# A change to a kernel

A Trainium2 kernel in Tile for eight cores. Each change is traced through the code before it is run; then its result is given, and at the end why.

## The kernel

This version passes the check below.

~~~python
import numpy as np
import ml_dtypes
import concourse.bass as bass
import concourse.tile as tile
from concourse import mybir
BF = mybir.dt.bfloat16
F32 = mybir.dt.float32
ACT = mybir.ActivationFunctionType
ALU = mybir.AluOpType
ENG = mybir.EngineType
GROUPS = [list(range(8))]
def input_shard_spec():
    ab = ("core_a", "core_b")
    abh = ("core_a", "core_b", "hbm")
    return {
        "L0_attn_dt_bias": (abh,),
        "L0_attn_A_log": (abh,),
        "L0_attn_D": (abh,),
        "L0_attn_norm_w": (abh,),
        "L0_attn_out_proj_w": (None, abh),
        "L0_ffn_w1": ("hbm", ab),
        "L0_ffn_w1_scale": ("hbm", ab),
        "L0_ffn_w3": ("hbm", ab),
        "L0_ffn_w3_scale": ("hbm", ab),
        "L0_ffn_w2": (ab, "hbm"),
        "L0_ffn_w2_scale": (ab, "hbm"),
    }
def kernel(tc, ins, outs):
    from contextlib import ExitStack
    nc = tc.nc
    V, S, PE, G, SY = nc.vector, nc.scalar, nc.tensor, nc.gpsimd, nc.sync
    x = ins["L0_attn_x"].rearrange("b (z p) d -> p (b z) d", p=128)
    w_in = ins["L0_attn_in_proj_w"]
    out = outs[0]
    es = ExitStack()
    with es:
        cst = es.enter_context(tc.tile_pool(name="cst", bufs=1))
        wk = es.enter_context(tc.tile_pool(name="wk", bufs=2))
        dr = es.enter_context(tc.tile_pool(name="dr", bufs=1, space=bass.MemoryType.DRAM))
        ps = es.enter_context(tc.tile_pool(name="ps", bufs=1, space=bass.MemoryType.PSUM))
        es.enter_context(tc.manual_schedule(engines={ENG.Activation, ENG.PE, ENG.DVE, ENG.Pool}))
        cnt = {}
        def mm(shape, dt, name):
            return ps.tile(shape, dt, name=name, tag="mm", bufs=5)
        pid = nc.partition_id()
        idn = np.zeros((128, 192), dtype=np.float32)
        idn[:, 0:128] = np.eye(128)
        idn[0:64, 128:192] = np.eye(64)
        idn[64:128, 128:192] = np.eye(64)
        ident_d = nc.inline_tensor(idn.astype(ml_dtypes.bfloat16), name="ident_c")
        cm = np.zeros((128, 896), dtype=np.float32)
        cm[:, 0:128] = np.triu(np.ones((128, 128)))
        cm[0, 128:192] = 1
        cm[1, 192:256] = 1
        for r in range(8):
            for p in range(16):
                for t in range(6):
                    cm[16 * r + p, 256 + 96 * t + 16 * t + p] = 1
                for t in range(2):
                    cm[16 * r + p, 832 + 32 * t + 16 * t + p] = 1
        cm_d = nc.inline_tensor(cm.astype(ml_dtypes.bfloat16), name="cm_c")
        idf_d = nc.inline_tensor(np.eye(16, dtype=np.float32), name="idf_c")
        xa = cst.tile([128, 8, 512], BF, name="xa")
        SY.dma_start(out=xa[:, 0:2, :], in_=x[:, 0:2, :])
        idt = cst.tile([128, 192], BF, name="idt")
        G.dma_start(out=idt[:], in_=ident_d[:, :])
        ident, ident2 = idt[:, 0:128], idt[:, 128:192]
        wn = cst.tile([128, 18, 512], BF, name="wn")
        S.dma_start(out=wn[:, 0:2, :], in_=w_in[16384:18432].rearrange("(n g p) d -> g p n d", n=2, g=8)[bass.ds(pid, 1)].rearrange("g p n d -> (g p) n d"))
        wn_dt = cst.tile([16, 512], BF, name="wn_dt")
        S.dma_start(out=wn_dt[:], in_=w_in[bass.ds(pid * 16 + 18432, 16), :])
        SY.dma_start(out=xa[:, 2:4, :], in_=x[:, 2:4, :])
        cwr = cst.tile([64, 128, 4], BF, name="cwr")
        cwd = ins["L0_attn_conv_w"].rearrange("(n p) o k -> n p (o k)", p=128)
        cwh = ins["L0_attn_conv_w"].rearrange("(j a p) o k -> j a p (o k)", a=2, p=128)
        for a in range(2):
            S.dma_start(out=cwr[32 * a : 32 * a + 1], in_=cwd[bass.ds(pid + (64 + 8 * a), 1), :, :])
            S.dma_start(out=cwr[32 * a + 1 : 32 * a + 5], in_=cwh[bass.ds(pid * 4, 4), a])
        rows = cst.tile([20, 128], BF, name="rows")
        V.memset(rows[:], 0.0)
        cb = ins["L0_attn_conv_b"]
        G.dma_start(out=rows[8:10, :], in_=cb[8192:10240].rearrange("(a g q) -> g a q", a=2, g=8)[bass.ds(pid, 1)].rearrange("g a q -> (g a) q"))
        G.dma_start(out=rows[10:18, :], in_=cb.rearrange("(n p) -> n p", p=128)[bass.ds(pid * 8, 8), :])
        for i, nm in enumerate(("dt_bias", "A_log")):
            G.dma_start(out=rows[18 + i : 19 + i, 0:16], in_=ins[f"L0_attn_{nm}"].rearrange("(o h) -> o h", o=1))
        G.dma_start(out=rows[0:8, :], in_=ins["L0_attn_norm_w"].rearrange("(n p) -> n p", p=128))
        def ld_w(t0, n, base):
            SY.dma_start(out=wn[:, t0 : t0 + n, :], in_=w_in[bass.ds(pid * 1024 + base, 128 * n), :].rearrange("(n p) d -> p n d", p=128))
        ld_w(2, 2, 8192)
        ld_w(4, 2, 8192 + 256)
        ld_w(6, 2, 8192 + 512)
        ld_w(8, 2, 8192 + 768)
        ld_w(10, 4, 0)
        ld_w(14, 4, 512)
        cmt = cst.tile([128, 896], BF, name="cmt")
        SY.dma_start(out=cmt[:], in_=cm_d[:, :])
        SY.dma_start(out=xa[:, 4:8, :], in_=x[:, 4:8, :])
        d28 = cst.tile([2, 8], BF, name="d28")
        SY.dma_start(out=d28[:], in_=ins["L0_attn_D"].rearrange("(c h) -> h c", h=2))
        idf = cst.tile([16, 16], F32, name="idf")
        SY.dma_start(out=idf[:], in_=idf_d[:, :])
        nhalf = cst.tile([128, 1], F32, name="nhalf")
        G.memset(nhalf[:], -0.5)
        zer = cst.tile([128, 256], BF, name="zer")
        V.memset(zer[:], 1.0)
        ones = cst.tile([128, 1], BF, name="ones")
        G.memset(ones[:], 1.0)
        hps = [cst.tile([128, 2, 260], BF, name=f"hp{i}") for i in range(5)]
        for t in hps:
            G.memset(t[:, :, 0:4], 0.0)
        wdtT = cst.tile([128, 4, 16], BF, name="wdtT")
        def rsqrt_eps(dst, src, mul):
            n, p = dst.shape[1], dst.shape[0]
            tmp = wk.tile([128, 8], F32, name="rs_tmp", bufs=3)
            V.tensor_scalar(out=tmp[0:p, 0:n], in0=src, scalar1=mul, scalar2=1e-5, op0=ALU.mult, op1=ALU.add)
            G.tensor_tensor(out=dst, in0=tmp[0:p, 0:n], in1=nhalf[0:p, 0:1].to_broadcast([p, n]), op=ALU.pow)
        xnT, lnst = {}, {}
        def stat_z(b, z):
            if z == 0:
                lnst[b] = (wk.tile([128, 2, 2], F32, name="mv"), wk.tile([128, 2], F32, name="ln_rs"))
            mv, rs = lnst[b]
            st = wk.tile([128, 6], F32, name="bn_st")
            V.bn_stats(out=st[:], in_=xa[:, 2 * b + z, :])
            V.bn_aggr(out=mv[:, z, :], in_=st[:])
            if z == 1:
                rsqrt_eps(rs[:], mv[:, :, 1], 1.0)
        def ln_stat(b):
            stat_z(b, 0)
            stat_z(b, 1)
        xns = {}
        def ln_n(b):
            mv, rs = lnst[b]
            xns[b] = []
            for z in range(2):
                xn = wk.tile([128, 512], BF, name="xn")
                V.tensor_scalar(out=xn[:], in0=xa[:, 2 * b + z, :], scalar1=mv[:, z, 0:1], scalar2=rs[:, z : z + 1], op0=ALU.subtract, op1=ALU.mult)
                xns[b].append(xn)
        def ln_t(b):
            xT = wk.tile([128, 4, 256], BF, name="xT", bufs=3)
            pt = mm([128, 4, 256], BF, "ptx")
            for z in range(2):
                for k in range(4):
                    PE.transpose(pt[:, k, 128 * z : 128 * z + 128], xns[b][z][:, 128 * k : 128 * k + 128], ident)
            if b % 2:
                S.copy(out=xT[:], in_=pt[:])
            else:
                V.tensor_copy(out=xT[:], in_=pt[:])
            xnT[b] = xT
        WT = cst.tile([128, 4, 2304], BF, name="WT")
        def wtrans(e2, eng):
            pt = mm([128, 4, 256], BF, "ptw")
            for k in range(4):
                for e in range(2):
                    if e2 < 5:
                        o_ = pt[:, k, :].rearrange("p (e a q) -> p a e q", e=2, a=2)[:, e]
                    else:
                        o_ = pt[:, k, 128 * e : 128 * e + 128]
                    PE.transpose(o_, wn[:, 2 * e2 + e, 128 * k : 128 * k + 128], ident)
            if eng is S:
                S.copy(out=WT[:, :, 256 * e2 : 256 * e2 + 256], in_=pt[:])
            else:
                V.tensor_copy(out=WT[:, :, 256 * e2 : 256 * e2 + 256], in_=pt[:])
        warm = mm([128, 256], F32, "warm")
        for i in range(30):
            PE.matmul(warm[:], lhsT=zer[:, 0:128], rhs=zer[:], start=True, stop=True)
        stat_z(0, 0)
        stat_z(0, 1)
        stat_z(1, 0)
        ln_n(0)
        stat_z(1, 1)
        ln_t(0)
        wtrans(0, S)
        ptd = mm([128, 4, 16], BF, "ptd")
        for k in range(4):
            PE.transpose(ptd[:, k, :], wn_dt[:, 128 * k : 128 * k + 128], idt[0:16, 0:16])
        V.tensor_copy(out=wdtT[:], in_=ptd[:])
        wtrans(1, V)
        ptr = mm([128, 68], BF, "ptr")
        for k in range(4):
            for a in range(2):
                for e in range(2):
                    c0 = 20 + 12 * k + 6 * e
                    PE.transpose(ptr[64 * a : 64 * a + 64, c0 : c0 + 5], cwr[32 * a : 32 * a + 5, 64 * e : 64 * e + 64, k], idt[32 * a : 32 * a + 5, 32 * a : 32 * a + 5])
        PE.transpose(ptr[:, 0:20], rows[:], idt[0:20, 0:20])
        par = cst.tile([128, 68], F32, name="par")
        V.tensor_copy(out=par[:, 0:20], in_=ptr[:, 0:20])
        V.tensor_copy(out=par[:, 20:68].rearrange("p (n j) -> p n j", j=6)[:, :, 0:5], in_=ptr[:, 20:68].rearrange("p (n j) -> p n j", j=6)[:, :, 0:5])
        dgw = cst.tile([128, 10, 4, 64], BF, name="dgw")
        def mk_dgw(c):
            V.tensor_tensor(out=dgw[:, c], in0=ident2.unsqueeze(1).to_broadcast([128, 4, 64]),
                            in1=par[:, 20 + 6 * (c % 2) + c // 2 : 68 : 12].unsqueeze(2).to_broadcast([128, 4, 64]), op=ALU.mult)
        Acol = cst.tile([16, 1], F32, name="Acol")
        S.activation(Acol[:], par[0:16, 19:20], ACT.Exp)
        V.tensor_scalar(out=Acol[:], in0=Acol[:], scalar1=-1.0, scalar2=None, op0=ALU.mult)
        tri = cmt[:, 0:128]
        dtts, asums, Acs, ads, ALs = {}, {}, {}, {}, {}
        def dt_mm(b):
            pd = mm([16, 256], F32, "pd")
            for k in range(4):
                PE.matmul(pd[:], lhsT=wdtT[:, k, :], rhs=xnT[b][:, k, :], start=(k == 0), stop=(k == 3))
            dt_ = wk.tile([16, 256], F32, name="dt_", bufs=2)
            S.activation(dt_[:], pd[:], ACT.Softplus, bias=par[0:16, 18:19])
            Acs[b] = dt_
        def dt_a(b):
            dt_ = Acs[b]
            V.tensor_scalar(out=dt_[:], in0=dt_[:], scalar1=0.0, scalar2=100.0, op0=ALU.max, op1=ALU.min)
            dtb = wk.tile([16, 256], BF, name="dtb", bufs=2)
            V.tensor_copy(out=dtb[:], in_=dt_[:])
            V.tensor_scalar(out=dt_[:], in0=dt_[:], scalar1=Acol[:, 0:1], scalar2=None, op0=ALU.mult)
            Ac = wk.tile([16, 256], F32, name="Ac", bufs=2)
            V.tensor_tensor_scan(out=Ac[:], data0=zer[0:16, :], data1=dt_[:], initial=0.0, op0=ALU.mult, op1=ALU.add)
            ad = dr.tile([16, 256], F32, name=f"ad{b}")
            SY.dma_start(out=ad[:], in_=Ac[:])
            ads[b] = ad
            Acs[b] = (dtb, Ac)
        def dt_b(b):
            dtb, Ac = Acs[b]
            pdt = mm([128, 2, 16], BF, "pdt")
            pas = mm([128, 2, 16], F32, "pas")
            for tb in range(2):
                PE.transpose(pdt[:, tb, :], dtb[:, 128 * tb : 128 * tb + 128], idt[0:16, 0:16])
            for tb in range(2):
                PE.transpose(pas[:, tb, :], Ac[:, 128 * tb : 128 * tb + 128], idf[:])
            dtt = wk.tile([128, 2, 16], BF, name="dtt")
            V.tensor_copy(out=dtt[:], in_=pdt[:])
            dtts[b] = dtt
            asum = wk.tile([128, 2, 16], F32, name="asum")
            V.tensor_copy(out=asum[:], in_=pas[:])
            asums[b] = asum
        def al_dma(b):
            ALs[b] = []
            for q in range(2):
                al = cst.tile([128, 8, 256], F32, name=f"AL{q}_{b}", tag=f"AL{q}")
                SY.dma_start(out=al[:], in_=ads[b][8 * q : 8 * q + 8, :].partition_broadcast(128))
                ALs[b].append(al)
        hsTs, sgs, xchs = {}, {}, {}
        hpb = {}
        def proj(b, c0):
            pp = mm([128, 2, 256], F32, "pp")
            for i in range(2):
                c = c0 + i
                for k in range(4):
                    PE.matmul(pp[:, i, :], lhsT=WT[:, k, 128 * c : 128 * c + 128], rhs=xnT[b][:, k, :], start=(k == 0 and i == 0), stop=(k == 3), skip_group_check=True)
            return pp
        def a_proj(b, j):
            pp = proj(b, 2 * j)
            hp = hps[cnt.setdefault("hp", 0) % 5]
            cnt["hp"] += 1
            hpb[j] = hp
            if b == 0 and j % 2 == 0:
                V.tensor_copy(out=hp[:, :, 4:260], in_=pp[:])
            else:
                S.copy(out=hp[:, :, 4:260], in_=pp[:])
        def a_conv(b, js):
            hsT = hsTs[b]
            pcs = [ps.tile([128, 2, 256], F32, name=f"pc{a}", tag=f"pc{a}", bufs=1) for a in range(2)]
            for i, j in enumerate(js):
                for k in range(4):
                    for e in range(2):
                        for a in range(2):
                            PE.matmul(pcs[a][64 * e : 64 * e + 64, i, :], lhsT=dgw[64 * a : 64 * a + 64, 2 * j + e, k, :],
                                      rhs=hpb[j][64 * a : 64 * a + 64, e, 1 + k : 257 + k], start=(k == 0 and i == 0), stop=(k == 3), skip_group_check=True)
            for i, j in enumerate(js):
                for a in range(2):
                    c = 2 * j + a
                    S.activation(hsT[:, c, :], pcs[a][:, i, :], ACT.Silu, bias=par[:, 8 + c : 9 + c])
        def g_tile(b, j):
            pp = proj(b, 10 + 2 * j)
            S.activation(sgs[b][:, 2 * j : 2 * j + 2, :], pp[:], ACT.Silu)
        def xch_half(b, z):
            if z == 0:
                xchs[b] = wk.tile([128, 2, 16, 64], BF, name="xch", bufs=2)
            xch = xchs[b]
            pt = mm([128, 16, 64], BF, "ptx2")
            ptf = pt[:].rearrange("p h d -> p (h d)")
            for c in range(8):
                PE.transpose(ptf[:, 128 * c : 128 * c + 128], hsTs[b][:, 2 + c, 128 * z : 128 * z + 128], ident)
            V.tensor_tensor(out=xch[:, z], in0=pt[:], in1=dtts[b][:, z, :].unsqueeze(2).to_broadcast([128, 16, 64]), op=ALU.mult)
        def a_thunks(b):
            hsTs[b] = wk.tile([128, 10, 256], BF, name="hsT")
            sgs[b] = wk.tile([128, 8, 256], BF, name="sg")
            d = {f"P{j}": (lambda j=j: a_proj(b, j)) for j in range(5)}
            d.update(C01=lambda: a_conv(b, (0, 1)), C23=lambda: a_conv(b, (2, 3)), C4=lambda: a_conv(b, (4,)))
            d.update({f"G{j}": (lambda j=j: g_tile(b, j)) for j in range(4)})
            d.update({f"X{z}": (lambda z=z: xch_half(b, z)) for z in range(2)})
            return d
        def go(d, names):
            for n_ in names.split():
                d[n_]()
        A = {0: a_thunks(0)}
        a0 = A[0]
        mk_dgw(0)
        mk_dgw(1)
        dt_mm(0)
        go(a0, "P0")
        wtrans(2, S)
        mk_dgw(2)
        mk_dgw(3)
        go(a0, "P1")
        ln_n(1)
        dt_a(0)
        wtrans(3, V)
        go(a0, "P2")
        ln_t(1)
        go(a0, "C01")
        dt_b(0)
        al_dma(0)
        dt_mm(1)
        wtrans(4, S)
        mk_dgw(4)
        mk_dgw(5)
        go(a0, "P3")
        wtrans(5, V)
        mk_dgw(6)
        mk_dgw(7)
        go(a0, "P4")
        dt_a(1)
        go(a0, "C23")
        wtrans(6, S)
        mk_dgw(8)
        mk_dgw(9)
        go(a0, "G0")
        wtrans(7, V)
        go(a0, "G1 C4")
        wtrans(8, S)
        dt_b(1)
        go(a0, "G2 G3")
        won = cst.tile([128, 4, 1024], BF, name="won")
        SY.dma_start(out=won[:], in_=ins["L0_attn_out_proj_w"].rearrange("(n p) i -> p n i", p=128))
        w1a = cst.tile([128, 4, 128], BF, name="w1a")
        w1b = cst.tile([128, 3, 128], BF, name="w1b")
        w3n = cst.tile([128, 7, 128], BF, name="w3n")
        w2n = cst.tile([128, 7, 128], BF, name="w2n")
        w1v = ins["L0_ffn_w1"].rearrange("(n p) d -> p n d", p=128)
        SY.dma_start(out=w1a[:], in_=w1v[:, 0:4, :])
        SY.dma_start(out=w1b[:], in_=w1v[:, 4:7, :])
        SY.dma_start(out=w3n[:], in_=ins["L0_ffn_w3"].rearrange("(n p) d -> p n d", p=128))
        SY.dma_start(out=w2n[:], in_=ins["L0_ffn_w2"].rearrange("o (n f) -> o n f", n=7))
        scl = cst.tile([128, 3, 7], BF, name="scl")
        for i, nm in enumerate(("w1", "w3", "w2")):
            SY.dma_start(out=scl[:, i, :], in_=ins[f"L0_ffn_{nm}_scale"].rearrange("a b -> (a b)").partition_broadcast(128))
        NT, T0 = (6, 2), (0, 6)
        xo = [cst.tile([16 * NT[h], 512], BF, name=f"xo{h}") for h in range(2)]
        xr = ins["L0_attn_x"].rearrange("b (z r p) d -> (b z) r p d", z=2, r=8)
        for t in range(8):
            h, u = (0, t) if t < 6 else (1, t - 6)
            SY.dma_start(out=xo[h][16 * u : 16 * u + 16, :], in_=xr[t, bass.ds(pid, 1), :, :].rearrange("r p d -> (r p) d"))
        pdc = mm([128, 8], F32, "pdc")
        PE.matmul(pdc[:], lhsT=cmt[0:2, 128:256], rhs=d28[:], start=True, stop=True)
        dcol = cst.tile([128, 8], F32, name="dcol")
        V.tensor_copy(out=dcol[:], in_=pdc[:])
        dgD = cst.tile([128, 8, 128], BF, name="dgD")
        WoT = cst.tile([128, 8, 512], BF, name="WoT")
        F3 = cst.tile([128, 8, 896], BF, name="F3")
        F2X = cst.tile([128, 7168], BF, name="F2X", tag="wn")
        F2 = F2X[:, 0:7168].rearrange("p (r f) -> p r f", r=8)
        fl = lambda t: t[:].rearrange("p j f -> p (j f)")
        def prep_wo(c):
            pt = mm([128, 512], BF, "pto")
            for o in range(4):
                PE.transpose(pt[:, 128 * o : 128 * o + 128], won[:, o, 128 * c : 128 * c + 128], ident)
            if c >= 6:
                S.activation(WoT[:, c, :], pt[:], ACT.Copy, scale=par[:, c : c + 1])
            else:
                V.tensor_scalar(out=WoT[:, c, :], in0=pt[:], scalar1=par[:, c : c + 1], scalar2=None, op0=ALU.mult)
        def prep_dgd(c0, c1):
            for c in range(c0, c1):
                G.tensor_scalar(out=dgD[:, c, :], in0=ident, scalar1=dcol[:, c : c + 1], scalar2=None, op0=ALU.mult)
        def prep_t(i):
            pt = mm([128, 7, 128], BF, "ptf")
            srcs = ((w1a, 0, 4), (w1b, 4, 7)) if i == 0 else (((w3n, w2n)[i - 1], 0, 7),)
            for t, j0, j1 in srcs:
                for j in range(j0, j1):
                    PE.transpose(pt[:, j, :], t[:, j - j0, :], ident)
            for t, j0, j1 in srcs:
                V.tensor_tensor(out=t[:], in0=pt[:, j0:j1, :], in1=scl[:, i, j0:j1].unsqueeze(2).to_broadcast([128, j1 - j0, 128]), op=ALU.mult)
        F1 = []
        def gather(*pairs):
            with tc.collective(replica_groups=GROUPS, shared_outs=[p[0] for p in pairs], sems=1) as cc:
                (recv,) = cc.sems
                n = sum(cc.remote_dma_broadcast_einops(d_, fl(t), remote_sem=recv, repeat="R p f -> S p R f") for d_, t in pairs)
                cc.wait_inc(recv, n, acquire=[p[0] for p in pairs])
        def prep_f32():
            gather((F3[:], w3n), (F2, w2n))
        def prep_f1():
            F1.append(cst.tile([128, 8, 512], BF, name="F1a", tag="xa"))
            F1.append(cst.tile([128, 8, 384], BF, name="F1b", tag="won"))
            gather((F1[0][:], w1a), (F1[1][:], w1b))
        M0s, M1s = {}, {}
        def e_thunks(b):
            hsT = hsTs[b]
            d = {}
            cb0 = wk.tile([128, 256], BF, name="cb0")
            cb1 = wk.tile([128, 128], BF, name="cb1")
            M0 = [wk.tile([128, 8, 256], BF, name="M0", bufs=2) for _ in range(2)]
            M1 = [wk.tile([128, 8, 128], BF, name="M1", bufs=2) for _ in range(2)]
            M0s[b], M1s[b] = M0, M1
            asum = asums[b]
            Ds = {}
            def cb():
                pcb = mm([128, 384], F32, "pcb")
                PE.matmul(pcb[:, 0:256], lhsT=hsT[:, 0, 0:128], rhs=hsT[:, 1, :], start=True, stop=True, skip_group_check=True)
                PE.matmul(pcb[:, 256:384], lhsT=hsT[:, 0, 128:256], rhs=hsT[:, 1, 128:256], start=False, stop=True, skip_group_check=True)
                V.tensor_tensor(out=cb0[:, 0:128], in0=pcb[:, 0:128], in1=tri, op=ALU.mult)
                V.tensor_copy(out=cb0[:, 128:256], in_=pcb[:, 128:256])
                V.tensor_tensor(out=cb1[:], in0=pcb[:, 256:384], in1=tri, op=ALU.mult)
            def sub(u):
                if u > 5:
                    return
                q, i = divmod(u, 3)
                l0, sb = (0 if i == 0 else 128), (1 if i == 2 else 0)
                if u == 4 and b == 3:
                    dw = cst.tile([128, 2, 8, 128], F32, name="dw", tag="WT")
                    Ds[4], Ds[5] = dw[:, 0], dw[:, 1]
                elif not (u == 5 and b == 3):
                    Ds[u] = wk.tile([128, 8, 128], F32, name="Dt", bufs=4)
                D = Ds[u]
                G.tensor_tensor(out=D[:], in0=ALs[b][q][:, :, l0 : l0 + 128],
                                in1=asum[:, sb, 8 * q : 8 * q + 8].unsqueeze(2).to_broadcast([128, 8, 128]), op=ALU.subtract)
            def mul(o_, c_, w):
                V.tensor_tensor(out=o_, in0=o_, in1=c_.unsqueeze(1).to_broadcast([128, 8, w]), op=ALU.mult)
            def clamp(u):
                V.tensor_scalar(out=Ds[u][:], in0=Ds[u][:], scalar1=0.0, scalar2=None, op0=ALU.min)
            def e_(u):
                q, i = divmod(u, 3)
                o_ = (M0[q][:, :, 0:128], M0[q][:, :, 128:256], M1[q][:])[i]
                S.activation(o_, Ds[u][:], ACT.Exp)
                if b < 3:
                    sub(u + 4)
            d["CB"] = cb
            d.update({f"D{u}": (lambda u=u: sub(u)) for u in range(6)})
            d.update({f"K{u}": (lambda u=u: clamp(u)) for u in (0, 2, 3, 5)})
            for q in range(2):
                d[f"M0{q}"] = lambda q=q: mul(M0[q][:], cb0[:], 256)
                d[f"M1{q}"] = lambda q=q: mul(M1[q][:], cb1[:], 128)
            d.update({f"E{u}": (lambda u=u: e_(u)) for u in range(6)})
            return d
        yrs = {}
        def y_thunks(b):
            hsT, sg, xch = hsTs[b], sgs[b], xchs[b]
            M0, M1 = M0s[b], M1s[b]
            g = sg
            pss = ps.tile([128, 2], F32, name="pss", tag="pss", bufs=1)
            def ss_mm(cp, g2):
                for i in range(2):
                    c = 2 * cp + i
                    for tb in range(2):
                        PE.matmul(pss[:, tb : tb + 1], lhsT=g2[:, i, 128 * tb : 128 * tb + 128], rhs=ones[:], start=(c == 0 and tb == 0), stop=(c == 7), skip_group_check=True)
            g2s = {}
            def y_(cp):
                py = ps.tile([128, 2, 256], F32, name="py", tag=f"pc{cp % 2}", bufs=1)
                pe_d = b >= 2
                for i in range(2 if pe_d else 0):
                    c = 2 * cp + i
                    for hh in range(2):
                        PE.matmul(py[64 * hh : 64 * hh + 64, i, :], lhsT=dgD[:, c, 64 * hh : 64 * hh + 64], rhs=hsT[:, 2 + c, :], start=(i == 0), stop=False, skip_group_check=True)
                for i in range(2):
                    c = 2 * cp + i
                    for hh in range(2):
                        h = 2 * c + hh
                        PE.matmul(py[64 * hh : 64 * hh + 64, i, :], lhsT=xch[:, 0, h, :], rhs=M0[h // 8][:, h % 8, :], start=(not pe_d and i == 0), stop=False, skip_group_check=True)
                    for hh in range(2):
                        h = 2 * c + hh
                        PE.matmul(py[64 * hh : 64 * hh + 64, i, 128:256], lhsT=xch[:, 1, h, :], rhs=M1[h // 8][:, h % 8, :], start=False, stop=(i == 1), skip_group_check=True)
                gc = g[:, 2 * cp : 2 * cp + 2, :]
                if pe_d:
                    V.tensor_tensor(out=gc, in0=py[:], in1=sg[:, 2 * cp : 2 * cp + 2, :], op=ALU.mult)
                else:
                    yd = wk.tile([128, 2, 256], BF, name="yd", bufs=1)
                    for i in range(2):
                        c = 2 * cp + i
                        V.scalar_tensor_tensor(out=yd[:, i, :], in0=hsT[:, 2 + c, :], scalar=dcol[:, c : c + 1], in1=py[:, i, :], op0=ALU.mult, op1=ALU.add)
                    V.tensor_tensor(out=gc, in0=yd[:], in1=sg[:, 2 * cp : 2 * cp + 2, :], op=ALU.mult)
                g2 = wk.tile([128, 2, 256], BF, name="g2", bufs=2)
                V.tensor_tensor(out=g2[:], in0=gc, in1=gc, op=ALU.mult)
                g2s[cp] = g2
            ysend = wk.tile([128, 2, 512], BF, name="ysend", bufs=1)
            rstd = wk.tile([128, 2], F32, name="rstd")
            def s_(cp):
                ss_mm(cp, g2s[cp])
                if cp == 3:
                    rsqrt_eps(rstd[:], pss[:], 1.0 / 1024.0)
            def o_(tb):
                po = mm([128, 512], F32, "po")
                for c in range(8):
                    PE.matmul(po[:], lhsT=g[:, c, 128 * tb : 128 * tb + 128], rhs=WoT[:, c, :], start=(c == 0), stop=(c == 7))
                pos[tb] = po
            def v_(tb):
                V.tensor_scalar(out=ysend[:, tb, :], in0=pos[tb][:], scalar1=rstd[:, tb : tb + 1], scalar2=None, op0=ALU.mult)
            def send():
                yrt = cst.tile([128, 2, 512], BF, name=f"yr{b}")
                yr = yrt[:]
                with tc.collective(replica_groups=GROUPS, shared_outs=[yr], sems=1) as cc:
                    (recv,) = cc.sems
                    inc = cc.remote_dma_broadcast_einops(
                        yr.rearrange("q z f -> q (z f)").rearrange_multi_partition("(R p) f -> R p f", R=8),
                        ysend[:].rearrange("q z f -> q (z f)").rearrange_multi_partition("(S p) f -> S p f", S=8),
                        remote_sem=recv, rearrange="R S p f -> S R p f")
                    cc.wait_inc(recv, inc, acquire=[yr])
                yrs[b] = yr
            d = {f"Y{i}": (lambda i=i: y_(i)) for i in range(4)}
            d.update({f"S{i}": (lambda i=i: s_(i)) for i in range(4)})
            pos = {}
            d.update({f"O{i}": (lambda i=i: o_(i)) for i in range(2)})
            d.update({f"V{i}": (lambda i=i: v_(i)) for i in range(2)})
            d["SEND"] = send
            return d
        osl = out.rearrange("b (z r p) d -> (b z) p r d", z=2, r=8)
        def ffn_gen(part):
            nt = NT[part]
            T = 16 * nt
            px = mm([T, 512], F32, "px")
            PE.matmul(px[:], lhsT=idt[0:T, 0:T], rhs=xo[part][:], start=True, stop=False)
            for u in range(nt):
                t = T0[part] + u
                c0 = 256 + 96 * u if part == 0 else 832 + 32 * u
                PE.matmul(px[:], lhsT=cmt[:, c0 : c0 + T], rhs=yrs[t // 2][:, t % 2, :], start=False, stop=(u == nt - 1))
            st = wk.tile([128, 6], F32, name="bn_st")
            V.bn_stats(out=st[0:T], in_=px[:])
            mv = wk.tile([128, 2], F32, name="mv2")
            V.bn_aggr(out=mv[0:T], in_=st[0:T])
            rs = wk.tile([128, 2], F32, name="ln_rs")
            rsqrt_eps(rs[0:T, 0:1], mv[0:T, 1:2], 1.0)
            x2 = cst.tile([128, 512], F32, name="x2a", tag="AL1") if part == 0 else wk.tile([128, 512], F32, name="x2b", bufs=1)
            V.tensor_copy(out=x2[0:T], in_=px[:])
            yield
            xn = wk.tile([128, 512], BF, name="xn")
            V.tensor_scalar(out=xn[0:T], in0=x2[0:T], scalar1=mv[0:T, 0:1], scalar2=rs[0:T, 0:1], op0=ALU.subtract, op1=ALU.mult)
            yield
            ptx = mm([128, 4, T], BF, "ptx")
            for k in range(4):
                PE.transpose(ptx[:, k, :], xn[0:T, 128 * k : 128 * k + 128], idt[0:T, 0:T])
            x2T = wk.tile([128, 4, T], BF, name=f"x2T{part}", bufs=1)
            V.tensor_copy(out=x2T[:], in_=ptx[:])
            yield
            hT = wk.tile([128, 14, T], BF, name=f"hT{part}", tag=f"hT{part % 2}", bufs=1)
            for (a0, a1) in (((0, 5), (5, 10), (10, 14)), ((0, 7), (7, 14)))[part]:
                n = a1 - a0
                pg = mm([128, n, T], F32, "pg")
                pu = mm([128, n, T], F32, "pu")
                for p_ in (pg, pu):
                    for j in range(n):
                        fh, fj = divmod(a0 + j, 7)
                        for k in range(4):
                            if p_ is pu:
                                lw = F3[:, 2 * k + fh, 128 * fj : 128 * fj + 128]
                            elif fj < 4:
                                lw = F1[0][:, 2 * k + fh, 128 * fj : 128 * fj + 128]
                            else:
                                lw = F1[1][:, 2 * k + fh, 128 * (fj - 4) : 128 * (fj - 4) + 128]
                            PE.matmul(p_[:, j, :], lhsT=lw, rhs=x2T[:, k, :], start=(j == 0 and k == 0), stop=(k == 3), skip_group_check=True)
                sgl = wk.tile([128, 512], BF, name="sgl")
                sv = sgl[:, 0 : n * T].rearrange("p (n t) -> p n t", n=n)
                S.activation(sv, pg[:], ACT.Silu)
                V.tensor_tensor(out=hT[:, a0:a1, :], in0=pu[:], in1=sv, op=ALU.mult)
                yield
            om = cst.tile([T, 512], BF, name=f"om{part}", tag=("wn_dt", "cwr")[part % 2])
            pf = mm([128, 4, T], F32, "pf")
            for o in range(4):
                for fb in range(14):
                    PE.matmul(pf[:, o, :], lhsT=F2[:, 2 * o + fb // 7, 128 * (fb % 7) : 128 * (fb % 7) + 128], rhs=hT[:, fb, :], start=(o == 0 and fb == 0), stop=(fb == 13), skip_group_check=True)
            yT = wk.tile([128, 4, T], BF, name=f"yT{part}", bufs=1)
            V.tensor_copy(out=yT[:], in_=pf[:])
            yield
            pfo = mm([T, 512], F32, "pfo")
            for o in range(4):
                PE.matmul(pfo[:, 128 * o : 128 * o + 128], lhsT=yT[:, o, :], rhs=ident, start=(o == 0), stop=True, skip_group_check=True)
            V.tensor_tensor(out=om[:], in0=pfo[:], in1=x2[0:T], op=ALU.add)
            oall = cst.tile([T, 8, 512], BF, name=f"oall{part}", tag=("WT", "AL0")[part])
            with tc.collective(replica_groups=GROUPS, shared_outs=[oall[:]], sems=1) as cc:
                (recv,) = cc.sems
                inc = cc.remote_dma_broadcast_einops(oall[:], om[:], remote_sem=recv, repeat="R p f -> S p R f")
                cc.wait_inc(recv, inc, acquire=[oall[:]])
            for u in range(nt):
                SY.dma_start(out=osl[T0[part] + u], in_=oall[16 * u : 16 * u + 16, :, :])
            yield
        def seq(names, *ds):
            for n_ in names.split():
                for d in ds:
                    if n_ in d:
                        d[n_]()
                        break
                else:
                    raise KeyError(n_)
        wo = {f"W{c}": (lambda c=c: prep_wo(c)) for c in range(8)}
        wo.update({f"F{i}": (lambda i=i: prep_t(i)) for i in range(3)})
        E = {}
        A[1] = a_thunks(1)
        E[0] = e_thunks(0)
        misc = {"L2": lambda: ln_stat(2), "L3": lambda: ln_stat(3), "N2": lambda: ln_n(2), "N3": lambda: ln_n(3), "T2": lambda: ln_t(2), "T3": lambda: ln_t(3)}
        seq("D0 D1 D2 L2 D3 CB P0 K0 X0 E0 P1 X1 N2 E1 K2 P2 W0 E2 P3 K3 M00 T2 W1 E3 W2 K5 P4 E4 L3 M10 W3 E5", misc, {k_: a0[k_] for k_ in ("X0", "X1")}, E[0], A[1], wo)
        al_dma(1)
        E[1] = e_thunks(1)
        seq("C01 W4 G0 N3 CB W5 C23 D0 G1 D1 T3 D2", A[1], E[1], wo, misc)
        seq("M01 M11", E[0])
        seq("K0 G2 F1 C4 D3 F2 G3 X0 K2 X1 K3", A[1], E[1], wo, misc)
        prep_f32()
        dt_mm(2)
        dt_mm(3)
        ffn = [ffn_gen(p) for p in range(2)]
        def nx(p, n=1):
            for _ in range(n):
                next(ffn[p], None)
        for b in (1, 2):
            A[b + 1] = a_thunks(b + 1)
            ex = dict(wo)
            ex["AL"] = lambda: al_dma(b + 1)
            ex["DG0"] = lambda: prep_dgd(0, 4)
            ex["DG1"] = lambda: prep_dgd(4, 8)
            ex["A2"] = lambda: dt_a(2)
            seq("Y0 E0 P0 Y1 A2 E1 P1 AL DG0 Y2 S0 W6 E2 P2 M00 Y3 S1 W7 E3 P3 K5 M10 E4 P4 O0 S2 S3 V0 E5 O1 V1 SEND" if b == 1 else
                "Y0 E0 P0 Y1 E1 P1 AL DG1 Y2 S0 E2 P2 M00 Y3 S1 E3 P3 K5 M10 E4 P4 O0 S2 S3 V0 E5 O1 V1 SEND", A[b + 1], E[b], y_thunks(b - 1), ex)
            if b == 1:
                dt_a(3)
                dt_b(2)
            E[b + 1] = e_thunks(b + 1)
            go(A[b + 1], "C01")
            go(E[b], "M01 M11")
            if b == 1:
                seq("D0 D1 G0 CB C23 D2 D3 K0 F0 G1 C4 G2", A[2], E[2], wo)
                dt_b(3)
                seq("K2 G3 X0 K3 X1", A[2], E[2], wo)
                prep_f1()
            else:
                seq("D0 D1 G0 CB C23 D2 D3 K0 G1 C4 G2 K2 G3 D4 D5 X0 K3 X1", A[3], E[3])
        seq("E0 Y0 E1 Y1 E2 Y2 S0 E3 M00 Y3 S1 K5 E4 S2 O0 S3 M10 E5 V0 M01 O1 V1 SEND M11", E[3], y_thunks(2))
        Y3 = y_thunks(3)
        go(Y3, "Y0 Y1 Y2 S0 Y3 S1 S2")
        nx(0)
        go(Y3, "S3 O0 V0")
        nx(0)
        go(Y3, "O1 V1 SEND")
        nx(0, 3)
        nx(1)
        nx(0, 2)
        nx(1, 1)
        nx(0, 9)
        nx(1, 9)
~~~

## The check

Each version is built for the chip and then run in the instruction-level simulator with its race detector on. The run must end, and the outputs must be finite and agree with the reference within bounds. A version can fail by a data race, a semaphore race, a deadlock, NaN or inf, wrong values, a read of memory that it has not written, or a refusal by the build. The simulator fills memory that was never written with NaN and refuses most reads of bytes that still belong to an earlier tile. Tile gives a tile its slot at its first write; tiles of one tag take their slots in the order in which the code first writes them, while other ready work may be reordered; a deadlock over slots is found when the kernel is built.

## Change 1, to the kernel above

~~~diff
--- before.py
+++ after.py
@@ -392,11 +392,18 @@
             d = {}
             cb0 = wk.tile([128, 256], BF, name="cb0")
             cb1 = wk.tile([128, 128], BF, name="cb1")
-            M0 = [wk.tile([128, 8, 256], BF, name="M0", bufs=2) for _ in range(2)]
-            M1 = [wk.tile([128, 8, 128], BF, name="M1", bufs=2) for _ in range(2)]
+            if b == 3:
+                big = cst.tile([128, 4, 8, 256], BF, name="big", tag="WT")
+                M0 = [big[:, 2 + q] for q in range(2)]
+                M1 = [wk.tile([128, 8, 128], BF, name="M1l", tag="xT", bufs=3) for q in range(2)]
+            else:
+                M0 = [wk.tile([128, 8, 256], BF, name="M0", bufs=2) for _ in range(2)]
+                M1 = [wk.tile([128, 8, 128], BF, name="M1", bufs=2) for _ in range(2)]
             M0s[b], M1s[b] = M0, M1
             asum = asums[b]
             Ds = {}
+            if b == 3:
+                wide = big[:, 0:2].bitcast(F32)
             def cb():
                 pcb = mm([128, 384], F32, "pcb")
                 PE.matmul(pcb[:, 0:256], lhsT=hsT[:, 0, 0:128], rhs=hsT[:, 1, :], start=True, stop=True, skip_group_check=True)
@@ -409,10 +416,9 @@
                     return
                 q, i = divmod(u, 3)
                 l0, sb = (0 if i == 0 else 128), (1 if i == 2 else 0)
-                if u == 4 and b == 3:
-                    dw = cst.tile([128, 2, 8, 128], F32, name="dw", tag="WT")
-                    Ds[4], Ds[5] = dw[:, 0], dw[:, 1]
-                elif not (u == 5 and b == 3):
+                if u >= 4 and b == 3:
+                    Ds[u] = wide[:, u - 4]
+                else:
                     Ds[u] = wk.tile([128, 8, 128], F32, name="Dt", bufs=4)
                 D = Ds[u]
                 G.tensor_tensor(out=D[:], in0=ALs[b][q][:, :, l0 : l0 + 128],
@@ -480,12 +486,15 @@
                 ss_mm(cp, g2s[cp])
                 if cp == 3:
                     rsqrt_eps(rstd[:], pss[:], 1.0 / 1024.0)
-            def o_(tb):
-                po = mm([128, 512], F32, "po")
-                for c in range(8):
-                    PE.matmul(po[:], lhsT=g[:, c, 128 * tb : 128 * tb + 128], rhs=WoT[:, c, :], start=(c == 0), stop=(c == 7))
-                pos[tb] = po
+            def o_(tb, c0=0, c1=8):
+                if c0 == 0:
+                    pos[tb] = mm([128, 512], F32, "po")
+                for c in range(c0, c1):
+                    PE.matmul(pos[tb][:], lhsT=g[:, c, 128 * tb : 128 * tb + 128], rhs=WoT[:, c, :], start=(c == 0), stop=(c == 7))
             def v_(tb):
+                if b == 3 and tb:
+                    S.activation(ysend[:, tb, :], pos[tb][:], ACT.Copy, scale=rstd[:, tb : tb + 1])
+                    return
                 V.tensor_scalar(out=ysend[:, tb, :], in0=pos[tb][:], scalar1=rstd[:, tb : tb + 1], scalar2=None, op0=ALU.mult)
             def send():
                 yrt = cst.tile([128, 2, 512], BF, name=f"yr{b}")
@@ -502,6 +511,7 @@
             d.update({f"S{i}": (lambda i=i: s_(i)) for i in range(4)})
             pos = {}
             d.update({f"O{i}": (lambda i=i: o_(i)) for i in range(2)})
+            d.update({f"O{i}{z}": (lambda i=i, z=z: o_(i, 4 * z, 4 * z + 4)) for i in range(2) for z in range(2)})
             d.update({f"V{i}": (lambda i=i: v_(i)) for i in range(2)})
             d["SEND"] = send
             return d
@@ -557,8 +567,11 @@
             om = cst.tile([T, 512], BF, name=f"om{part}", tag=("wn_dt", "cwr")[part % 2])
             pf = mm([128, 4, T], F32, "pf")
             for o in range(4):
-                for fb in range(14):
-                    PE.matmul(pf[:, o, :], lhsT=F2[:, 2 * o + fb // 7, 128 * (fb % 7) : 128 * (fb % 7) + 128], rhs=hT[:, fb, :], start=(o == 0 and fb == 0), stop=(fb == 13), skip_group_check=True)
+                for fb in range(a0):
+                    PE.matmul(pf[:, o, :], lhsT=F2[:, 2 * o + fb // 7, 128 * (fb % 7) : 128 * (fb % 7) + 128], rhs=hT[:, fb, :], start=(o == 0 and fb == 0), stop=False, skip_group_check=True)
+            for o in range(4):
+                for fb in range(a0, 14):
+                    PE.matmul(pf[:, o, :], lhsT=F2[:, 2 * o + fb // 7, 128 * (fb % 7) : 128 * (fb % 7) + 128], rhs=hT[:, fb, :], start=False, stop=(fb == 13), skip_group_check=True)
             yT = wk.tile([128, 4, T], BF, name=f"yT{part}", bufs=1)
             V.tensor_copy(out=yT[:], in_=pf[:])
             yield
@@ -622,17 +635,20 @@
                 seq("K2 G3 X0 K3 X1", A[2], E[2], wo)
                 prep_f1()
             else:
-                seq("D0 D1 G0 CB C23 D2 D3 K0 G1 C4 G2 K2 G3 D4 D5 X0 K3 X1", A[3], E[3])
-        seq("E0 Y0 E1 Y1 E2 Y2 S0 E3 M00 Y3 S1 K5 E4 S2 O0 S3 M10 E5 V0 M01 O1 V1 SEND M11", E[3], y_thunks(2))
+                Y2 = y_thunks(2)
+                seq("D0 D1 G0 CB Y0 Y1 C23 D2 D3 K0 G1 C4 G2 K2 G3 D4 D5 X0 K3 Y2 X1 Y3", A[3], E[3], Y2)
+        go(E[3], "E0 E1 E2 E3 E4 E5 K5")
+        go(Y2, "S0 S1 S2 O0 S3")
+        go(E[3], "M00 M10")
+        go(Y2, "V0 O1")
         Y3 = y_thunks(3)
-        go(Y3, "Y0 Y1 Y2 S0 Y3 S1 S2")
+        go(Y3, "Y0 Y1")
+        go(Y2, "V1 SEND")
+        go(E[3], "M01 M11")
+        go(Y3, "O00 S0 O10 S1 Y2 Y3 S2 O01 S3 O11 V0 V1 SEND")
+        nx(0, 5)
+        nx(1)
         nx(0)
-        go(Y3, "S3 O0 V0")
-        nx(0)
-        go(Y3, "O1 V1 SEND")
-        nx(0, 3)
         nx(1)
-        nx(0, 2)
-        nx(1, 1)
         nx(0, 9)
         nx(1, 9)
~~~

### Trace

1. The diff, in order.
- `e_thunks`: for `b == 3`, `M0` becomes `big[:, 2]` and `big[:, 3]` (tag "WT"), and `M1` becomes two "M1l" tiles of tag "xT" with three slots. `wide` is a float32 bitcast of `big[:, 0:2]`.
- `sub`: `Ds[4]` and `Ds[5]` of b=3 come from `wide` instead of `dw`.
- `o_`: takes a range of `c`; new names O00, O01, O10, O11.
- `v_`: for b=3, tb=1 it runs on ScalarE.
- `ffn_gen`: the `pf` loop is split at `a0`.
- Driver: Y0..Y3 of b=2 move into the A[3] sequence. E0..E5 and K5 of b=3 are issued in one run. The Y3 and ffn order changes.

2. Space and life of tag "WT". `WT` has 4*2304*2 = 18432 bytes per partition, `big` has 4*8*256*2 = 16384, and `oall0` has 8192, so the slot does not grow. `big` is first written by D4 on Pool, after "G3" in the same string. G3 of b=3 is the last `proj` to read `WT`. E0 writes `big[:, 2]` later. `oall0` is written in the last ffn stage, after the Y matmuls of b=3. The lives are in sequence.

3. Views of `big`. `big[:, 0:2]` is [128, 2, 8, 256] BF, so its float32 form is [128, 2, 8, 128], and `wide[:, 0]` is the [128, 8, 128] that `sub` needs. D4 fills block 0, D5 block 1, E0/E1 block 2 and E3/E4 block 3, with no overlap.

4. Tag "xT". A slot is [128, 4, 256] BF = 2048 bytes, and M1l [128, 8, 128] BF is 2048 bytes. Four xT tiles are followed by two M1l tiles. E2 first writes M1l[0] and E5 first writes M1l[1], when xT of b=1 and b=2 have had their last `proj` read. Slots exist for both.

5. Early Y0 and Y1 of b=2. They use heads 0..7, so `M0[0]` and `M1[0]`, written by M00 and M10 earlier in loop b=2. Y2 and Y3 use q=1; `go(E[b], "M01 M11")` precedes the whole string. `xch` of b=2 was made by X0 and X1 in loop b=1. The banks pc0 and pc1 go C01, Y0/Y1, C23, C4, Y2/Y3, each freed by a ScalarE or VectorE read issued before the next user. Data is ready.

6. Does `g2` with `bufs=2` deadlock, since four are written before S0? VectorE stops at the g2 of Y2 until S0 on the PE. The PE, after Y2, has the transposes of X1 (one mm slot of five, earlier ones being freed by G3's Silu and X0's multiply), then Y3 in pc1 (freed by C4's Silu), then S0, which reads g2 of Y0, already written. None of these needs VectorE past the stopped instruction. S0 frees the first slot, S1 the second; S2 then waits for Y2's g2, which now runs. No cycle.

7. `pss` and `ysend`, one slot each. S3 of b=2 reads `pss` before S0 of b=3 writes its own. V0, V1 and SEND of b=2 all precede V0 of b=3. In order.

8. `o_` halves. O00 and O10 open two separate `po` tiles, one bank each, with c=0 starting; O01 and O11 continue at c=4..7 without start. Under the Trainium skill's PSUM page a first_mm clears only its own bank, so the interleaving does not lose sums. O00 needs `g` of Y0 and Y1 only. `WoT` c=4..7 is long built. V1 on ScalarE reads PSUM and writes SBUF with a [128,1] scale, a legal form.

9. `pf`. After the chunk loop, `a0` is 10 for part 0 and 7 for part 1. The first pass covers fb 0..a0-1 for o=0..3 with one start at o=0, fb=0; other o find cleared bits and overwrite, and the second pass accumulates. 4*96*4 = 1536 bytes is within a bank. All 14 fb are covered.

10. ffn order. Part 0 reads tokens t=0..5, so yrs 0..2, all sent. `nx(1)` needs yrs[3], and SEND of Y3 precedes it. `nx(0, 5)` reaches the second chunk; the later calls exhaust both generators. Order holds.

11. The run `go(E[3], "E0 E1 E2 E3 E4 E5 K5")`. Before, the string read "K5 E4 ... E5". K5 is `V.tensor_scalar(out=Ds[5]..., scalar1=0.0, op0=ALU.min)`, and E5 is `S.activation(o_, Ds[u][:], ACT.Exp)` with o_ = `M1[1]`. K0, K2 and K3 still precede E0, E2 and E3. E5 now reads `Ds[5]` as D5 wrote it, and K5 clamps it afterwards as a later write that waits for the read. The clamp reaches nobody, since nothing reads Ds[5] again.

12. Does the missing clamp matter? For u=5, q=1, i=2, so l0=128 and sb=1: the block is A[l] - A[s] for l and s both in 128..255. A is a running sum of dt times `Acol`, and `Acol` is -exp(A_log), so A falls. Where l ≥ s the difference is at most 0 and the clamp changes nothing. Where l < s it is positive, up to the sum of dt*|A| over 127 steps. M11 multiplies by `cb1`, which `tri` sets to 0 there. A finite exp gives 0; an exp beyond the float32 range gives inf, and inf*0 is NaN. So only overflow decides.

13. Size of that exponent. float32 overflows above about 88.7. With dt near softplus(0) = 0.69 and |A| = 1, 127 steps give about 88; with |A| above 1 the limit is passed well inside the block. The printed lines do not give A_log or dt_bias, so certainty is missing. The code supplies a hint: K1 and K4 are absent, where l-s is always positive, and K0, K2, K3, K5 exist exactly for the four diagonal blocks.

14. Reach. M1[1] of b=3 is `rhs` in Y2 and Y3 of b=3. NaN at s > l columns enters `py`, then `pss`, `rstd` and `ysend`, and through SEND every core's tokens of b=3. It is on every schedule, since both the read by E5 and the write by K5 are fixed in code order.

15. Weighing. Slots, banks, flags and early reads close. The one fault is K5 after E5, which leaves exp of positive differences in a diagonal block; overflow times the mask's zero gives NaN. The remaining doubt is whether the inputs keep the exponent under 88.7. Forecast: NaN on the way to the outputs of b=3.

Verdict before the run: it produces NaN or inf (chance of passing: 13 in 100).

### Result

The version produced NaN or inf.

~~~text
concourse.bass_interp.WorkerFailure: Worker process crashed during simulation: 1 (exit code 1), 2 (exit code 1), 3 (exit code 1), 4 (exit code 1), 7 (exit code 1), 8 (exit code 1)
Worker 1 raised bass_rust.NonfiniteError: dt.float32@big_1684_set+1024:[[4096, 128], [1, 1024]]_acted has 65024 nonfinite elements, 49.609375%
(The other workers' errors are in this exception's `raised`, and on stderr.)
~~~

## Trying a fix

Step 11: K5 follows E5. Offset 1024 in rows of 4096 float32 is `wide[:, 1]`, thus `Ds[5]`. The message's 65024 is 8*128*127/2, every strictly future pair of eight heads, which K5 must clamp before `ACT.Exp`, as K0, K2 and K3 do for their blocks.

~~~diff
--- before.py
+++ after.py
@@ -638,5 +638,5 @@
                 Y2 = y_thunks(2)
                 seq("D0 D1 G0 CB Y0 Y1 C23 D2 D3 K0 G1 C4 G2 K2 G3 D4 D5 X0 K3 Y2 X1 Y3", A[3], E[3], Y2)
-        go(E[3], "E0 E1 E2 E3 E4 E5 K5")
+        go(E[3], "E0 E1 E2 E3 K5 E4 E5")
         go(Y2, "S0 S1 S2 O0 S3")
         go(E[3], "M00 M10")
~~~

K5 now clamps `Ds[5]` after D5 and before E5, so the exponent never exceeds 0. E5 newly waits for VectorE, whose g2 writes of Y2 and Y3 wait for S0 and S1 on the PE; those need only earlier g2 tiles and no exp, so no cycle forms. No tile or byte is added. The remaining risk is a later fault in the halved O sums, the `pf` split or the tail order, which the crash hid. Chance of passing: 90 in 100.

The patched version passed the check.

The run confirms that clamping `Ds[5]` before E5 suffices in the simulator (not run on a chip). It is a cure: E5 gives up its start ahead of VectorE's clamp, and every part of the change stays. K5 directly before E5 would serve too. The forecast's "no exp" holds for the E run of b=3 only: on the PE, Y2 and Y3 of b=2 stand ahead of S0 and read exp results of b=2, issued earlier.

## Why change 1 failed

The deciding rule comes from the code's arithmetic: a mask applied by multiplication after exp removes finite values only, so an exponent that can grow large enough to overflow must be bounded before exp, here by K5's clamp. Before the change, `K5 E4` ahead of `E5` protected these lines.

On a chip the wrong order stands as well: inf times `cb1`'s zero in M11 is NaN, which feeds Y2 and Y3. No chip run was made.

The trace in hindsight. The forecast was right. Step 11 decided it, with step 12 supplying the overflow and mask arithmetic. Step 13 rested on assumed input sizes, since `A_log` and `dt_bias` are not printed; the result settles that doubt, because on worker 1 even one-step differences overflowed. The checker met the nonfinite values at E5's own output, ahead of the NaN that steps 12 and 14 follow through M11; that later path was not reached. The patched version keeps the views, slots, early Y thunks and split sums of steps 2 to 10 and passes, so those closed doubts hold in the simulator. No second fault showed.

To carry over. When a reordering moves an exp, or the clamp of its input, and the result is later masked by multiplication with zero, check that each clamp which keeps the exp finite still stands before the exp that reads that tile; here that means each diagonal block.
